# A change to a kernel

A Trainium2 kernel in raw Bass. Each change is traced through the code before it is run; then its result is given, and at the end why.

## The inputs

From the reference program:

~~~python
kernel_name = 'mk_cond_seq_d2_seqx_r8_9f6b7b'
~~~

The reference program's inputs, by name, type and shape:

~~~text
x: float32 [128, 32, 128]
cond_1024: float32 [128, 128]
L0_cond_Wqkv: float32 [128, 384]
L0_cond_bqkv: float32 [384]
L0_cond_Wproj: float32 [128, 128]
L0_cond_bproj: float32 [128]
L0_cond_W1: float32 [128, 512]
L0_cond_b1: float32 [512]
L0_cond_W2: float32 [512, 128]
L0_cond_b2: float32 [128]
L0_cond_Wt: float32 [128, 768]
L0_cond_bt: float32 [768]
L0_cond_g1: float32 [128]
L0_cond_be1: float32 [128]
L0_cond_g2: float32 [128]
L0_cond_be2: float32 [128]
L1_cond_norm1_w: float32 [128]
L1_cond_film1_w: float32 [128, 256]
L1_cond_film1_b: float32 [256]
L1_cond_q_w: float32 [128, 128]
L1_cond_q_b: float32 [128]
L1_cond_k_w: float32 [128, 128]
L1_cond_k_b: float32 [128]
L1_cond_v_w: float32 [128, 128]
L1_cond_v_b: float32 [128]
L1_cond_proj_w: float32 [128, 128]
L1_cond_proj_b: float32 [128]
L1_cond_norm2_w: float32 [128]
L1_cond_film2_w: float32 [128, 256]
L1_cond_film2_b: float32 [256]
L1_cond_mlp_w1: float32 [128, 512]
L1_cond_mlp_b1: float32 [512]
L1_cond_mlp_w2: float32 [512, 128]
L1_cond_mlp_b2: float32 [128]
~~~

## The kernel

This version passes the check below. Parts that the changes do not touch are left out, as marked.

~~~python
from contextlib import ExitStack
import concourse.bass as bass
from concourse import mybir
F32 = mybir.dt.float32
ALU = mybir.AluOpType
ACT = mybir.ActivationFunctionType
AX_X = mybir.AxisListType.X
P = 128
D = 128
NB = 128
L = 32
H, HD = 16, 8
FF = 512
NC = FF // P
TB = P // L
NT = NB * L // P
TG = 4
NG = NT // TG
GB = TG * TB
GN = TG * P
HQ = 4
VW = HD + 1
# ... lines 23 to 30 stand in the diff
    W_ALL += _n
C_NAMES = [("bt", 6), ("g1", 1), ("be1", 1), ("g2", 1), ("be2", 1), ("bq", 1), ("bk", 1), ("bv", 1), ("b1_0", NC),
           ("n1", 1), ("n2", 1), ("f1b", 2), ("f2b", 2), ("q1b", 1), ("v1b", 1), ("b1_1", NC)]
C_AT, C_ALL = {}, 0
# ... lines 35 to 37 left out
R_NAMES = ["gate0", "gate1", "bproj0", "b2_0", "bproj1", "b2_1"]
def build(nc, x, cond, weights, columns, rows, out):
    with ExitStack() as ctx:
        def sb(name, shape):
            return ctx.enter_context(nc.sbuf_tensor(name, shape, F32))
        def sem(name):
            return ctx.enter_context(nc.semaphore(name))
        gates_d = nc.dram_tensor("gates_scratch", [TB, 2, NT, D], F32, kind="Internal").ap()
        values_d = nc.dram_tensor("values_scratch", [2, P, TG * OW], F32, kind="Internal").ap()
        X = sb("X", [P, NT, D])
        gate = sb("gate", [P, 2, NT, D])
        W = sb("W", [P, W_ALL])
        col = sb("col", [P, C_ALL])
        row = sb("row", [P, len(R_NAMES), D])
# ... lines 52 to 61 stand in the diff
        v_sb, mk, rstd, shift = (sb(n, [P, 2, TG]) for n in ("v_sb", "mk", "rstd", "shift"))
        sqm = sb("sqm", [P, TG])
        xhat = sb("xhat", [P, 2, GN])
        hA, h = sb("hA", [P, 2, GN]), sb("h", [P, 2, GN])
        Qs, Ks = sb("Qs", [P, 2, GN]), sb("Ks", [P, 2, GN])
        Vs = sb("Vs", [P, 2, TG * OW])
        Kx = sb("Kx", [P, 2, HQ, GN])
        Vx = sb("Vx", [P, 2, HQ, GB * HQ * VW])
        smax = sb("smax", [P, 2, TB * HQ])
        Sc = sb("Sc", [P, GN])
        Ss, St = sb("Ss", [P, 2, 2, GN]), sb("St", [P, GN])
# ... lines 73 to 75 left out
        xg, yG = sb("xg", [P, 2, GN]), sb("yG", [P, GN])
        max1, den1, rden1 = sb("max1", [P, TG]), sb("den1", [P, TG]), sb("rden1", [P, TG])
        ssq, squares = sb("ssq", [P, 2, TG]), sb("squares", [P, TG, D])
        eps1 = sb("eps1", [P, 1])
        wqk = sb("wqk", [D, D + 2])
        gT = Kx
# ... lines 82 to 95 stand in the diff
        xhat_ready, hT_ready, hA_ready, h_ready = (
            sem(n) for n in ("xhat_ready", "hT_ready", "hA_ready", "h_ready"))
        xg_ready, y_ready, y_used, x_updated = (
            sem(n) for n in ("xg_ready", "y_ready", "y_used", "x_updated"))
        q_ready, k_ready, v0_ready = sem("q_ready"), sem("k_ready"), sem("v0_ready")
        q_moved, k_moved, v_moved, k_placed = (sem(n) for n in ("q_moved", "k_moved", "v_moved", "k_placed"))
        k_spread = [sem(f"k_spread{i}") for i in range(2)]
        v_stored = [sem(f"v_stored{i}") for i in range(2)]
        v_spread = [sem(f"v_spread{i}") for i in range(2)]
        s_ready, s_copied, pv_done = sem("s_ready"), sem("s_copied"), sem("pv_done")
        smax_ready = [sem(f"smax_ready{i}") for i in range(2)]
        s_shifted = [sem(f"s_shifted{i}") for i in range(2)]
# ... lines 108 to 115 left out
        def w(name, i=0, n=D):
            at = W_AT[name][0] + i * n
            return W[:, at:at + n]
        def c(name, i=0):
            at = C_AT[name][0] + i
            return col[:, at:at + 1]
        def r(name):
            return row[:, R_NAMES.index(name), :]
# ... lines 124 to 127 left out
        def by_seq(ap):
            return ap.rearrange("p (b t) -> p b t", t=L)
        def over_keys(ap):
            return ap.unsqueeze(2).broadcast_to([P, TG, L])
        def wait(eng, s, n):
            if not isinstance(n, int) or n > 0:
                eng.wait_ge(s, n)
        def group_steps(eng, step, first=1, turns=3):
# ... lines 136 to 149 left out
        def x_tile(gg, t):
            if isinstance(gg, int):
                return slice((gg % NG) * TG + t, (gg % NG) * TG + t + 1)
            return bass.ds((gg % NG) * TG + t, 1)
# ... lines 154 to 172 left out
        @block.sync
        def _(sp):
            xv = x.rearrange("(i p) d -> p i d", p=P)
# ... lines 176 to 189 stand in the diff
                sp.wait_ge(v_moved, g + 1)
                wait(sp, v_spread[p], 16 * HQ * (g // 2))
                sp.dma_start(values_d[p], Vs[:, p, :]).then_inc(v_stored[p], 16)
                sp.wait_ge(v_stored[p], 16 * (g // 2 + 1))
                wait(sp, pv_done, 2 * g - 2)
# ... lines 195 to 198 left out
            def spread_gates(i, n, pieces):
                size = NT // pieces
                tiles = slice(n * size, (n + 1) * size)
                wait(sp, gates_in[i], 16 * TB * n)
                for b in range(TB):
# ... lines 204 to 219 stand in the diff
                    sp.wait_ge(k_ready, NG)
                    sp.wait_ge(q_ready, NG)
                    at, up0 = W_AT["Wqkv"][0], W_AT["W1_0"][0]
                    sp.dma_start(W[:, at:at + 2 * D], weights[:, up0:up0 + 2 * D]).then_inc(wup_in, 16)
# ... lines 224 to 236 left out
        def _(pool):
# ... lines 238 to 258 left out
            def subtract_max(g, half):
                hh = 2 * g + half
                pool.wait_ge(smax_ready[1], hh + 1)
                wait(pool, st_ready[1], hh - 1)
                pool.tensor_tensor(by_seq(Ss[:, half, 1, :]), by_seq(Sc[:, :]),
                                   smax[:, 1, :].unsqueeze(2).broadcast_to([P, TB * HQ, L]),
                                   ALU.subtract).then_inc(s_shifted[1], 1)
            def keep(phase, g, p):
                gg = phase * NG + g
                wait(pool, x_updated, gg)
                pool.tensor_tensor(by_tile(xg[:, p, :]), X[:, x_group(g), :], biases(phase), ALU.add).then_inc(xg_ready, 1)
            def add_gated(phase, g):
                gg = phase * NG + g
                pool.wait_ge(y_used, gg + 2)
                at = x_group(g) if isinstance(g, int) else bass.ds((gg + NG) % NG * TG, TG)
# ... lines 274 to 299 stand in the diff
                pool.wait_ge(rstd_ready, gg + 1)
                if isinstance(gg, int) and gg == 2 * NG + 3:
                    pool.wait_ge(hT_ready, gg)
                else:
                    pool.wait_ge(hT_ready, gg - 1)
                at = x_group(gg % NG) if isinstance(gg, int) else bass.ds(gg % NG * TG, TG)
# ... lines 306 to 345 left out
        def _(dve):
            links = [0]
            def link(ins):
                links[0] += 1
                ins.then_inc(dve_pre, 1)
                dve.wait_ge(dve_pre, links[0])
# ... lines 352 to 362 left out
            def row_stats(gg, tiles=range(TG)):
                for t in tiles:
                    last = dve.bn_stats(stats[:, t, :], X[:, x_tile(gg, t), :])
                if tiles[-1] == TG - 1:
                    last.then_inc(stats_done, 1)
# ... lines 368 to 383 left out
            def modulate(gg, p, stats_of=None):
                if stats_of is not None:
                    dve.wait_ge(stats_done, stats_of + 1)
                dve.wait_ge(hT_ready, gg + 1)
                wait(dve, h_ready, gg - 1)
                dve.tensor_tensor(by_seq(hA[:, p, :]), by_seq(hT_ps[:, :]),
                                  A[:, seqs(gg)].unsqueeze(2).broadcast_to([P, GB, L]), ALU.mult).then_inc(hA_ready, 1)
# ... lines 391 to 404 left out
            def row_max(g, half, odd):
                hh = 2 * g + half
                if odd:
                    dve.wait_ge(s_copied, hh + 1)
                else:
                    dve.wait_ge(s_ready, hh + 1)
                dve.tensor_reduce(smax[:, odd, :], by_seq(Sc[:, :] if odd else bank[4][:, :]), AX_X,
                                  ALU.max).then_inc(smax_ready[odd], 1)
            def subtract_max(g, half):
                hh = 2 * g + half
                dve.wait_ge(smax_ready[0], hh + 1)
                wait(dve, st_ready[0], hh - 1)
                dve.tensor_tensor(by_seq(Ss[:, half, 0, :]), by_seq(bank[4][:, :]),
                                  smax[:, 0, :].unsqueeze(2).broadcast_to([P, TB * HQ, L]),
                                  ALU.subtract).then_inc(s_shifted[0], 1)
            def turn(g, half):
                hh = 2 * g + half
                dve.wait_ge(s_shifted[0], hh + 1)
                wait(dve, pt_ready[0], hh)
                dve.transpose(St[:, :], Ss[:, half, 0, :]).then_inc(st_ready[0], 1)
            def shift_scores(g, half):
                row_max(g, half, 0)
# ... lines 427 to 437 stand in the diff
                dve.wait_ge(pv_done, hh + 1)
                dve.reciprocal(rden[:, half, :].unsqueeze(2), o_bank[:, :, HD:VW]).then_inc(rden_ready, 1)
                dve.wait_ge(rden_ready, hh + 1)
                dve.tensor_tensor(On[:, p, 2 * P * half:2 * P * (half + 1)].rearrange("p (n d) -> p n d", d=HD),
                                  o_bank[:, :, 0:HD], rden[:, half, :].unsqueeze(2).broadcast_to([P, 2 * H, HD]),
                                  ALU.mult).then_inc(o_used, 1)
# ... lines 444 to 461 left out
            def move_v1(g, p):
# ... lines 463 to 465 left out
                dve.tensor_tensor(by_tile(Vs[:, p, 0:GN]), by_tile(bank[4][:, :]), biases(2), ALU.add).then_inc(v1_moved, 1)
            def first_stats(gg):
                dve.wait_ge(x_in[gg], 16)
                row_stats(gg)
                dve.wait_ge(stats_done, gg + 1)
# ... lines 471 to 546 stand in the diff
                    gg = phase * NG + g
                    skipped = 0 if phase == 1 else NG
                    if isinstance(g, int) and g == 0:
# ... lines 550 to 595 left out
            for half in range(2):
                dve.wait_ge(y_ready, 4 * NG + half)
                lo, hi = 2 * half, 2 * half + 2
                dve.tensor_tensor(X[:, NT - TG + lo:NT - TG + hi, :], by_tile(bank[6 + half][:, :])[:, lo:hi, :],
                                  by_tile(xg[:, 1, :])[:, lo:hi, :], ALU.add).then_inc(x_updated, 1)
# ... lines 601 to 612 stand in the diff
                    act.wait_ge(rstd_ready, gg + 1)
                    if isinstance(gg, int) and gg == 3 * NG + 3:
                        act.wait_ge(hT_ready, gg)
                    else:
                        wait(act, hT_ready, gg - 1)
                for t in tiles:
                    last = act.activation(xhat[:, p, P * t:P * (t + 1)], X[:, x_tile(gg, t), :], ACT.Identity,
                                          bias=shift[:, p, t:t + 1], scale=rstd[:, p, t:t + 1])
                if tiles[-1] == TG - 1:
                    last.then_inc(xhat_ready, 1)
# ... lines 623 to 648 stand in the diff
                    act.activation(PT[:, n, :], turned[:, :], ACT.Exp).then_inc(pt_ready[n], 1)
            def move_o(g, p):
                act.wait_ge(ot_ready, g + 1)
                act.activation(OTs[:, p, :], ot_bank(g)[:, :], ACT.Copy).then_inc(ot_moved, 1)
            def gelus(m, p, chunks=range(NC)):
                for n in chunks:
                    if not (isinstance(m, int) and m == 0 and n < 2):
                        act.wait_ge(u_ready, NC * m + n + 1)
# ... lines 657 to 685 stand in the diff
                    copy_scores(g + 1, 0)
                else:
                    apply(g + 3, 1 - p)
                exps(g, 1)
# ... lines 690 to 742 left out
        def _(pe):
            pe.wait_ge(consts_ready, 1)
            pe.wait_ge(cond_in, 16)
            pe.transpose(bank[1][:, 0:NB], c_tok[:, :], ident[:, :]).then_inc(condT_ready, 1)
            def rows_T(gg, p):
                pe.wait_ge(xhat_ready, gg + 1)
                wait(pe, hA_ready, gg)
# ... lines 750 to 768 stand in the diff
                for n in chunks:
                    wait(pe, g_ready, NC * (m - 1) + n + 1)
                    last = pe.matmul(bank[2 + n][:, :], w(f"W1_{phase // 2}", n), h[:, p, :], start=True, stop=True)
                    last.then_inc(u_ready, 3 if isinstance(m, int) and m == 0 and n == 2 else 1)
            def queries0(g, p):
                pe.wait_ge(h_ready, g + 1)
                wait(pe, v_moved, g)
                pe.matmul(bank[2][:, :], w("Wqkv", 0), h[:, p, :], start=True, stop=True).then_inc(q_ready, 1)
            def keys0(g, p):
                pe.wait_ge(h_ready, g + 1)
                if isinstance(g, int) and g < 3:
                    wait(pe, k_moved, g)
                else:
# ... lines 782 to 789 stand in the diff
                    last = pe.matmul(to[:, t], h[:, p, P * t:P * (t + 1)], by_r if t % 2 else by_a, start=True, stop=True)
                last.then_inc(v0_ready, 1)
            def wait_scores(g, p, half, k):
                hh = 2 * g + half
                wait(pe, s_shifted[0], hh)
# ... lines 795 to 804 stand in the diff
                        rows_of, at = slice(L * a, L * (a + 1)), rows_at(b, a)
                        last = pe.matmul(bank[4 + odd(b)][at:at + L, P * (b % TB):P * (b % TB + 1)],
                                         Qs[rows_of, p, L * b:L * (b + 1)], Kx[rows_of, p, :, L * b:L * (b + 1)],
                                         start=True, stop=True)
                last.then_inc(s_ready, 1)
            def scores_T(g, half):
# ... lines 811 to 813 left out
                for n in range(GB // 4):
                    at = slice(P * n, P * (n + 1))
                    last = pe.transpose(bank[7][:, at], Ss[:, half, 1, at], ident[:, :])
                last.then_inc(st_ready[1], 1)
            def weigh0(g, p, half, following=None):
# ... lines 819 to 824 left out
                for n in range(HQ):
                    if n == HQ - 1 and following is not None:
                        wait_scores(*following)
                    for b in of_half(half):
                        at = L * (b % TB)
                        from_ = P * (b % TB) + (rows_at(b, n) if odd(b) else L * n)
                        to = (odd_o if odd(b) else even_o)[at:at + L, n]
# ... lines 832 to 834 left out
            def output_T(g, p):
# ... lines 836 to 845 left out
            def project0(g, p):
                pe.wait_ge(ot_moved, g + 1)
                pe.wait_ge(y_used, g + 1)
                for t in range(TG):
# ... lines 850 to 895 stand in the diff
                    scores0(1 - p, 0)
# ... lines 897 to 906 stand in the diff
                    queries0(g + 2, p)
                if last:
                    pe.wait_ge(s_shifted[0], 2 * NG)
                    pe.wait_ge(s_copied, 2 * NG)
                    up(1, 0, 0, (2, 3))
                else:
# ... lines 913 to 919 stand in the diff
            attention0(NG - 1, 1, NG // 2 - 1)
            def down(phase, g, p, y=(y_ps, y_ps)):
                gg, m = phase * NG + g, (phase // 2) * NG + g
# ... lines 923 to 1019 left out
def kernel(x, cond_1024, L0_cond_Wqkv, L0_cond_bqkv, L0_cond_Wproj, L0_cond_bproj, L0_cond_W1, L0_cond_b1,
# ... lines 1021 to 1027 left out
    def heads(m, *order):
        return m.reshape(m.shape[:-1] + (HQ, HQ, HD)).transpose(*range(m.ndim - 1), *(m.ndim - 1 + n for n in order)).reshape(m.shape)
    def chunks(m):
        return m.reshape(-1, P, m.shape[-1]).swapaxes(0, 1).reshape(P, -1)
    wqkv = np.asarray(L0_cond_Wqkv).reshape(D, 3, D)
# ... lines 1033 to 1039 stand in the diff
          "bk": heads(bqkv[1], 0, 2, 1), "bv": bqkv[2], "b1_0": L0_cond_b1, "n1": L1_cond_norm1_w, "n2": L1_cond_norm2_w,
          "f1b": L1_cond_film1_b, "f2b": L1_cond_film2_b, "q1b": L1_cond_q_b, "v1b": L1_cond_v_b,
          "b1_1": L1_cond_mlp_b1}
# ... lines 1043 to 1057 left out
~~~

## The check

Each version is built for the chip and then run in the instruction-level simulator with its race detector on. The run must end, and the outputs must be finite and agree with the reference within bounds. A version can fail by a data race, a semaphore race, a deadlock, NaN or inf, wrong values, a read of memory that it has not written, or a refusal by the build. The simulator fills memory that was never written with NaN and refuses most reads of bytes that still belong to an earlier tile. The race detector takes semaphore waits and drains, with what follows from them, as order. Queue order serves between TensorE's matmuls and transposes, except in the row-tile case below; on another engine it does not order a compute instruction's write after an earlier compute instruction's read, whatever the distance. It also counts as data races, when nothing orders them, two engines on one PSUM bank and 32-partition quadrant, reads included; two matmuls from different row tiles of one tiling mode into one bank and quadrant; and two Pool instructions in which different Q7 cores both read or both write the same 16 partitions, the cores being counted from each operand's start partition. A wait on an engine's compute instruction covers its earlier compute instructions. Most reads of SBUF or PSUM bytes last written under another tensor's name are refused, padding included.

## Change 1, to the kernel above

~~~diff
--- before.py
+++ after.py
@@ -23,8 +23,8 @@
 OW = H * VW
 SCALE0 = HD ** -0.5
 SCALE1 = D ** -0.5
-W_NAMES = [("Wt", 6 * D), ("film1", 2 * D), ("film2", 2 * D), ("Wproj", D), ("v1", D), ("proj1", D),
-           ("Wqkv", 3 * D), ("W1_0", FF), ("W2_0", FF), ("q1T", D), ("k1T", D + 1), ("W1_1", FF), ("W2_1", FF)]
+W_NAMES = [("Wt", 6 * D), ("Wqkv", 3 * D), ("film1", 2 * D), ("film2", 2 * D), ("Wproj", D), ("v1T", D), ("proj1", D),
+           ("W1_0", FF), ("W2_0", FF), ("q1T", D), ("k1T", D + 1), ("W1_1", FF), ("W2_1", FF)]
 W_AT, W_ALL = {}, 0
 for _name, _n in W_NAMES:
     W_AT[_name] = (W_ALL, _n)
@@ -52,10 +52,11 @@
         c_tok, eT, warm = sb("c_tok", [NB, D]), sb("eT", [D, NB]), sb("warm", [P, 1])
         cT, sT = sb("cT", [D, NB]), sb("sT", [D, NB])
         A, B = sb("A", [D, 4 * NB]), sb("B", [D, 4 * NB])
-        t_mul, one_plus = sb("t_mul", [D, NB]), sb("one_plus", [D, 8])
+        t_mul, one_plus = sb("t_mul", [D, NB]), sb("one_plus", [D, 4])
+        ag0, ab0 = sb("ag0", [D, 1]), sb("ab0", [D, 1])
         gate_b = sb("gate_b", [NB, 2 * D])
-        vT, wvp = sb("vT", [D, D]), sb("wvp", [D, D])
-        q_bias, r_mask = sb("q_bias", [D, 1]), sb("r_mask", [D, HQ])
+        wvp = sb("wvp", [D, D])
+        q_bias, r_mask, r_bias = sb("q_bias", [D, 1]), sb("r_mask", [D, HQ]), sb("r_bias", [D, HQ])
         ident, minus_half = sb("ident", [P, P]), sb("minus_half", [P, TG])
         kind = sb("kind", [P, 3, 4 * NG])
         stats, mv = sb("stats", [P, TG, 6]), sb("mv", [P, TG, 3])
@@ -82,14 +83,17 @@
         bank = [ctx.enter_context(nc.psum_tensor(f"bank{i}", [P, 512], F32)) for i in range(8)]
         hT_ps, y_ps = bank[0], bank[1]
         x_in = [sem(f"x_in{i}") for i in range(5)]
-        cond_in, col_in, row_in, wt_in, wrest_in, wmlp_in, wup_in = (sem(n) for n in ("cond_in", "col_in", "row_in", "wt_in", "wrest_in", "wmlp_in", "wup_in"))
+        cond_in, col_in, row_in, wt_in, wt01_in, wqkv_in, wrest_in, wmlp_in, wup_in = (sem(n) for n in ("cond_in", "col_in", "row_in", "wt_in", "wt01_in", "wqkv_in", "wrest_in", "wmlp_in", "wup_in"))
         consts_ready, zeros_ready = sem("consts_ready"), sem("zeros_ready")
         exp_c, dve_pre = sem("exp_c"), sem("dve_pre")
         condT_ready, ct_ready = sem("condT_ready"), sem("ct_ready")
+        film_act, film_copied, film_chain = sem("film_act"), sem("film_copied"), sem("film_chain")
+        half_xhat, half_T, half_A, half_h, half_q, half_q_moved, half_k, half_k_moved, k2_ready = (
+            sem(n) for n in ("half_xhat", "half_T", "half_A", "half_h", "half_q", "half_q_moved", "half_k", "half_k_moved", "k2_ready"))
         film_ready, gate_ready, ab_ready = sem("film_ready"), sem("gate_ready"), sem("ab_ready")
         gates_stored = sem("gates_stored")
         gates_in = [sem(f"gates_in{i}") for i in range(2)]
-        fold_ready, fold_copied, rows_ready = sem("fold_ready"), sem("fold_copied"), sem("rows_ready")
+        fold_ready, rows_ready = sem("fold_ready"), sem("rows_ready")
         wqk_ready, wqk_copied = sem("wqk_ready"), sem("wqk_copied")
         stats_done, mv_done, v_ready, rstd_ready = sem("stats_done"), sem("mv_done"), sem("v_ready"), sem("rstd_ready")
         pool_chain, dve_chain = sem("pool_chain"), sem("dve_chain")
@@ -176,14 +180,16 @@
             ov = out.rearrange("(i p) d -> p i d", p=P)
             sp.dma_start(c_tok[:, :], cond).then_inc(cond_in, 16)
             sp.dma_start(X[:, 0:TG, :], xv[:, 0:TG, :]).then_inc(x_in[0], 16)
-            lo, hi = W_AT["Wt"][0], W_AT["Wproj"][0]
-            sp.dma_start(W[:, lo:hi], weights[:, lo:hi]).then_inc(wt_in, 16)
-            for g in range(1, 4):
+            lo, mid, hi = W_AT["Wt"][0], W_AT["Wt"][0] + 2 * D, W_AT["Wqkv"][0]
+            sp.dma_start(W[:, lo:mid], weights[:, lo:mid]).then_inc(wt01_in, 16)
+            sp.dma_start(X[:, TG:2 * TG, :], xv[:, TG:2 * TG, :]).then_inc(x_in[1], 16)
+            sp.dma_start(W[:, mid:hi], weights[:, mid:hi]).then_inc(wt_in, 16)
+            for g in range(2, 4):
                 sp.dma_start(X[:, TG * g:TG * (g + 1), :], xv[:, TG * g:TG * (g + 1), :]).then_inc(x_in[g], 16)
             sp.dma_start(X[:, 4 * TG:, :], xv[:, 4 * TG:, :]).then_inc(x_in[4], 16)
             def spread_k(g, p):
                 sp.wait_ge(k_moved, g + 1)
-                sp.wait_ge(s_ready, 2 * g - 2)
+                wait(sp, s_ready, 2 * g - 2)
                 for r in range(HQ):
                     sp.dma_start(Kx[r:P:HQ, p, r, :], Ks[r:P:HQ, p, :]).then_inc(k_spread[p], 16)
             def spread_v(g, p):
@@ -204,16 +210,18 @@
                     sp.dma_start(gate[L * b:L * (b + 1), i, tiles, :].rearrange("p t d -> p (t d)"),
                                  gates_d[b:b + 1, i, tiles, :].rearrange("o t d -> o (t d)")
                                  .broadcast_to([L, size * D])).then_inc(gates_in[i], 16)
+            sp.wait_ge(zeros_ready, 2)
+            spread_v(0, 0)
+            spread_k(1, 1)
             sp.wait_ge(gate_ready, 1)
             for b in range(TB):
                 sp.dma_start(gates_d[b].rearrange("i t d -> t i d"),
                              gate_b[b:NB:TB, :].rearrange("t (i d) -> t i d", i=2)).then_inc(gates_stored, 16)
-            sp.wait_ge(zeros_ready, 1)
-            spread_v(0, 0)
-            sp.wait_ge(gates_stored, 16 * TB)
-            spread_gates(0, 0, NG)
             for g in range(1, NG):
                 spread_v(g, g % 2)
+                if g == 1:
+                    sp.wait_ge(gates_stored, 16 * TB)
+                    spread_gates(0, 0, NG)
                 if g < NG - 1:
                     spread_k(g + 1, (g + 1) % 2)
                 if g == NG - 2:
@@ -274,26 +282,66 @@
                 pool.tensor_tensor(by_tile(yG[:, :]), by_tile(yG[:, :]), gate[:, phase, at, :], ALU.mult).then_inc(xg_ready, 1)
                 pool.wait_ge(xg_ready, gg + 1)
                 pool.tensor_tensor(X[:, at, :], X[:, at, :], by_tile(yG[:, :]), ALU.add).then_inc(x_updated, 1)
-            pool.memset(Vx[:, :, :, :], 0.0).then_inc(zeros_ready, 1)
+            def add_shift_half(half):
+                if half == 0:
+                    pool.wait_ge(ab_ready, 1)
+                    pool.wait_ge(half_A, 1)
+                else:
+                    pool.wait_ge(hA_ready, 1)
+                at, of = slice(GN // 2 * half, GN // 2 * (half + 1)), slice(GB // 2 * half, GB // 2 * (half + 1))
+                pool.tensor_tensor(by_seq(h[:, 0, at]), by_seq(hA[:, 0, at]),
+                                   B[:, of].unsqueeze(2).broadcast_to([P, GB // 2, L]),
+                                   ALU.add).then_inc(half_h if half == 0 else h_ready, 1)
+            def film0_rest():
+                at, scale, shift_by = slice(NB, 2 * NB), xg[:, 0, NB:2 * NB], xg[:, 0, 0:NB]
+                pool.tensor_scalar(t_mul[:, :], scale, one_plus[:, 1:2], c("be2"), ALU.add, ALU.mult)
+                pool.tensor_scalar(A[:, at], scale, one_plus[:, 1:2], c("g2"), ALU.add, ALU.mult)
+                pool.tensor_scalar(B[:, at], shift_by, c("bt", 3), None, ALU.add).then_inc(film_chain, 1)
+                pool.wait_ge(film_chain, 1)
+                pool.tensor_tensor(B[:, at], B[:, at], t_mul[:, :], ALU.add).then_inc(ab_ready, 1)
+            def film1():
+                pool.wait_ge(film_copied, 3)
+                for phase, (n_, f) in ((2, ("n1", "f1b")), (3, ("n2", "f2b"))):
+                    at = slice(phase * NB, (phase + 1) * NB)
+                    scale, shift_by = (xg[:, 1, (2 * phase - 4 + n) * NB:(2 * phase - 3 + n) * NB] for n in range(2))
+                    pool.tensor_scalar(A[:, at], scale, one_plus[:, phase:phase + 1], c(n_), ALU.add, ALU.mult)
+                    last = pool.tensor_scalar(B[:, at], shift_by, c(f, 1), None, ALU.add)
+                last.then_inc(ab_ready, 1)
+            def fold():
+                pool.wait_ge(film_copied, 4)
+                pool.tensor_copy(wvp[:, :], yG[:, 0:D]).then_inc(x_updated, 1)
+                pool.tensor_tensor(r("bproj0"), yG[:, D:2 * D], r("bproj0"), ALU.add)
+                pool.tensor_tensor(r("bproj1"), yG[:, 2 * D:3 * D], r("bproj1"), ALU.add).then_inc(rows_ready, 1)
+            pool.memset(Vx[:, 0, :, :], 0.0).then_inc(zeros_ready, 1)
+            pool.memset(Kx[:, 1, :, :], 0.0)
             power(0, 0)
+            add_shift_half(0)
+            add_shift_half(1)
             power(1, 1)
-            pool.wait_ge(ab_ready, 1)
-            add_shift(0, 0)
+            pool.wait_ge(film_copied, 2)
+            pool.wait_ge(row_in, 16)
+            pool.tensor_tensor(gate_b[:, :], xg[:, 0, 2 * NB:4 * NB], row[:, 0:2, :].rearrange("p i d -> p (i d)"),
+                               ALU.add).then_inc(gate_ready, 1)
+            film0_rest()
             add_shift(1, 1)
+            subtract_max(0, 0)
+            film1()
             power(2, 0)
-            pool.memset(yG[:, :], 0.0).then_inc(x_updated, 1)
-            subtract_max(0, 0)
             def attention0(g, p):
                 first = isinstance(g, int) and g == 0
                 if not first:
                     power(g + 3, 1 - p)
                 subtract_max(g, 1)
+                if first:
+                    pool.wait_ge(k2_ready, 2)
                 add_shift(g + 2, p, 0, g)
                 if first:
                     power(3, 1)
                 if known(g, 0, NG - 1):
                     subtract_max(g + 1, 0)
-                if not first:
+                if first:
+                    fold()
+                else:
                     pool.wait_ge(gates_in[0], 16 * TB * g)
                     add_gated(0, g - 1)
             def scale_rows(gg, p):
@@ -427,11 +475,30 @@
                 subtract_max(g, half)
                 row_max(g, half, 1)
                 turn(g, half)
-            def place_k(g):
-                dve.wait_ge(k_moved, g + 1)
+            def place_k_low(half):
+                dve.wait_ge(k2_ready, half + 1)
+                at, k_ps = slice(GN // 2 * half, GN // 2 * (half + 1)), bank[5][:, GN // 2:GN] if half == 0 else bank[6][:, 0:GN // 2]
                 for r in (0, 1):
-                    last = dve.tensor_scalar(Kx[:, g, r, :], Ks[:, g, :], r_mask[:, r:r + 1], None, ALU.mult)
+                    last = dve.tensor_scalar(Kx[:, 0, r, at], k_ps, c("bk"), r_mask[:, r:r + 1], ALU.add, ALU.mult)
                 last.then_inc(k_placed, 1)
+            def apply_first(gg):
+                dve.wait_ge(pool_chain, gg + 2)
+                for t in range(TG):
+                    last = dve.tensor_scalar(xhat[:, gg, P * t:P * (t + 1)], X[:, x_tile(gg, t), :].rearrange("p t d -> p (t d)"),
+                                             mk[:, gg, t:t + 1], rstd[:, gg, t:t + 1], ALU.add, ALU.mult)
+                    if gg == 0 and t == TG // 2 - 1:
+                        last.then_inc(half_xhat, 1)
+                last.then_inc(xhat_ready, 1)
+            def modulate_half(half):
+                at, of = slice(GN // 2 * half, GN // 2 * (half + 1)), slice(GB // 2 * half, GB // 2 * (half + 1))
+                if half == 0:
+                    dve.wait_ge(film_act, 2)
+                    dve.wait_ge(half_T, 1)
+                else:
+                    dve.wait_ge(hT_ready, 1)
+                dve.tensor_tensor(by_seq(hA[:, 0, at]), by_seq((hT_ps if half == 0 else y_ps)[:, at]),
+                                  A[:, of].unsqueeze(2).broadcast_to([P, GB // 2, L]),
+                                  ALU.mult).then_inc(half_A if half == 0 else hA_ready, 1)
             o_bank = bank[6][:, 0:2 * OW].rearrange("p (n w) -> p n w", w=VW)
             def normalise(g, p, half):
                 hh = 2 * g + half
@@ -471,76 +538,55 @@
                 aggregate(gg, gg % 2, True)
             dve.wait_ge(condT_ready, 1)
             dve.tensor_copy(cT[:, :], bank[1][:, 0:NB]).then_inc(ct_ready, 1)
-            first_stats(0)
+            dve.wait_ge(col_in, 16)
+            for n, (name, i) in enumerate((("bt", 1), ("bt", 4), ("f1b", 0), ("f2b", 0))):
+                last = dve.tensor_scalar(one_plus[:, n:n + 1], c(name, i), 1.0, None, ALU.add)
+            link(last)
+            dve.tensor_scalar(ag0[:, :], c("g1"), one_plus[:, 0:1], None, ALU.mult)
+            dve.tensor_scalar(ab0[:, :], c("be1"), one_plus[:, 0:1], c("bt", 0), ALU.mult, ALU.add)
+            dve.tensor_scalar(r_bias[:, :], r_mask[:, :], c("bk"), None, ALU.mult)
+            dve.tensor_scalar(q_bias[:, :], c("bq"), SCALE0, None, ALU.mult).then_inc(film_chain, 1)
             dve.wait_ge(exp_c, 1)
             link(dve.tensor_scalar(sT[:, :], eT[:, :], 1.0, None, ALU.add))
             link(dve.reciprocal(eT[:, :], sT[:, :]))
+            first_stats(0)
             dve.tensor_tensor(sT[:, :], cT[:, :], eT[:, :], ALU.mult).then_inc(y_used, 1)
-            dve.wait_ge(col_in, 16)
-            for n, (name, i) in enumerate((("bt", 1), ("bt", 4), ("f1b", 0), ("f2b", 0))):
-                dve.tensor_scalar(one_plus[:, n:n + 1], c(name, i), 1.0, None, ALU.add)
-            link(dve.tensor_scalar(q_bias[:, :], c("bq"), SCALE0, None, ALU.mult))
-            dve.wait_ge(x_in[1], 16)
-            row_stats(1)
-            def film0(phase, g_, be, sh):
-                dve.wait_ge(film_ready, phase + 1)
-                at = slice(phase * NB, (phase + 1) * NB)
-                scale_ps = bank[6 + phase][:, NB:2 * NB]
-                shift_ps = bank[6 + phase][:, 0:NB]
-                link(dve.tensor_scalar(t_mul[:, :], scale_ps, one_plus[:, phase:phase + 1], c(be), ALU.add, ALU.mult))
-                dve.tensor_scalar(A[:, at], scale_ps, one_plus[:, phase:phase + 1], c(g_), ALU.add, ALU.mult)
-                dve.scalar_tensor_tensor(out=B[:, at], in0=shift_ps, scalar=c("bt", sh), in1=t_mul[:, :],
-                                         op0=ALU.add, op1=ALU.add).then_inc(ab_ready, 1)
-            dve.wait_ge(stats_done, 2)
-            aggregate(1, 1, True)
-            film0(0, "g1", "be1", 0)
-            dve.wait_ge(ab_ready, 1)
-            modulate(0, 0)
-            dve.wait_ge(row_in, 16)
-            dve.wait_ge(film_ready, 2)
-            dve.tensor_tensor(gate_b[:, 0:D], bank[4][:, 0:D], r("gate0"), ALU.add)
-            dve.tensor_tensor(gate_b[:, D:2 * D], bank[4][:, D:2 * D], r("gate1"), ALU.add).then_inc(gate_ready, 1)
+            apply_first(0)
+            modulate_half(0)
+            dve.tensor_tensor(B[:, 0:NB], bank[5][:, 0:NB], t_mul[:, :], ALU.add).then_inc(ab_ready, 1)
+            modulate_half(1)
+            first_stats(1)
+            place_k_low(0)
+            apply_first(1)
+            row_max(0, 0, 0)
+            subtract_max(0, 0)
             modulate(1, 1)
-            film0(1, "g2", "be2", 3)
+            row_max(0, 0, 1)
+            turn(0, 0)
+            place_k_low(1)
             first_stats(2)
-            place_k(0)
-            shift_scores(0, 0)
-            place_k(1)
-            def film1():
-                dve.wait_ge(film_ready, 3)
-                for phase, (n_, f) in ((2, ("n1", "f1b")), (3, ("n2", "f2b"))):
-                    at = slice(phase * NB, (phase + 1) * NB)
-                    scale_ps = bank[3][:, (2 * phase - 4) * NB:(2 * phase - 3) * NB]
-                    shift_ps = bank[3][:, (2 * phase - 3) * NB:(2 * phase - 2) * NB]
-                    dve.tensor_scalar(A[:, at], scale_ps, one_plus[:, phase:phase + 1], c(n_), ALU.add, ALU.mult)
-                    last = dve.tensor_scalar(B[:, at], shift_ps, c(f, 1), None, ALU.add)
-                last.then_inc(ab_ready, 1)
             def attention0(g, p):
-                first = isinstance(g, int) and g == 0
-                last = isinstance(g, int) and g == NG - 1
-                if not first:
-                    normalise(g - 1, 1 - p, 1)
+                if isinstance(g, int) and g == 0:
+                    shift_scores(0, 1)
+                    normalise(0, 0, 0)
+                    first_stats(3)
+                    modulate(2, 0)
+                    shift_scores(1, 0)
+                    dve.wait_ge(x_in[4], 16)
+                    row_stats(4)
+                    dve.wait_ge(stats_done, 5)
+                    aggregate(4, 0, True)
+                    return
+                normalise(g - 1, 1 - p, 1)
                 shift_scores(g, 1)
                 modulate(g + 2, p)
-                if first:
-                    dve.wait_ge(x_in[4], 16)
-                    first_stats(3)
-                    film1()
-                    dve.wait_ge(fold_ready, 1)
-                    dve.tensor_copy(vT[:, :], y_ps[:, 0:D]).then_inc(fold_copied, 1)
                 row_stats(g + 4)
                 normalise(g, p, 0)
-                if not last:
+                if not (isinstance(g, int) and g == NG - 1):
                     shift_scores(g + 1, 0)
                 dve.wait_ge(stats_done, g + 5)
-                if not first:
-                    dve.wait_ge(rows_ready, 1)
-                    update(0, g - 1, 1 - p)
-                else:
-                    dve.wait_ge(fold_ready, 2)
-                    dve.tensor_copy(wvp[:, :], y_ps[:, D:2 * D])
-                    dve.tensor_tensor(r("bproj0"), y_ps[:, 2 * D:3 * D], r("bproj0"), ALU.add)
-                    dve.tensor_tensor(r("bproj1"), y_ps[:, 3 * D:4 * D], r("bproj1"), ALU.add).then_inc(rows_ready, 1)
+                dve.wait_ge(rows_ready, 1)
+                update(0, g - 1, 1 - p)
                 aggregate(g + 4, p, True)
             def mlp(phase):
                 def step(g, p):
@@ -601,12 +647,13 @@
         @block.scalar
         def _(act):
             act.dma_start(col[:, :], columns).then_inc(col_in, 16)
-            lo, hi = W_AT["Wproj"][0], W_AT["W1_0"][0]
-            act.dma_start(W[:, lo:hi], weights[:, lo:hi]).then_inc(wrest_in, 16)
             act.wait_ge(consts_ready, 1)
             act.activation(warm[:, :], minus_half[:, 0:1], ACT.Exp)
+            lo, mid, hi = W_AT["Wqkv"][0], W_AT["film1"][0], W_AT["W1_0"][0]
+            act.dma_start(W[:, lo:mid], weights[:, lo:mid]).then_inc(wqkv_in, 16)
             act.wait_ge(ct_ready, 1)
             act.activation(eT[:, :], cT[:, :], ACT.Exp, scale=-1.0).then_inc(exp_c, 1)
+            act.dma_start(W[:, mid:hi], weights[:, mid:hi]).then_inc(wrest_in, 16)
             act.dma_start(row[:, :, :], rows.unsqueeze(0).broadcast_to([P, len(R_NAMES), D])).then_inc(row_in, 16)
             def apply(gg, p, tiles=range(TG)):
                 if tiles[0] == 0:
@@ -623,26 +670,43 @@
             def move_q(g, p):
                 act.wait_ge(q_ready, g + 1)
                 act.activation(Qs[:, p, :], bank[2][:, :], ACT.Identity, bias=q_bias[:, :], scale=SCALE0).then_inc(q_moved, 1)
-            def place_k(g):
-                act.wait_ge(k_moved, g + 1)
+            def move_q_half(half):
+                at = slice(GN // 2 * half, GN // 2 * (half + 1))
+                act.wait_ge(half_q if half == 0 else q_ready, 1)
+                act.activation(Qs[:, 0, at], bank[2][:, at], ACT.Identity, bias=q_bias[:, :],
+                               scale=SCALE0).then_inc(half_q_moved if half == 0 else q_moved, 1)
+            def place_k_high(half):
+                at = slice(GN // 2 * half, GN // 2 * (half + 1))
+                act.wait_ge(half_k if half == 0 else k_ready, 1)
                 for r in (2, 3):
-                    last = act.activation(Kx[:, g, r, :], Ks[:, g, :], ACT.Copy, scale=r_mask[:, r:r + 1])
-                last.then_inc(k_placed, 1)
+                    last = act.activation(Kx[:, 0, r, at], bank[3][:, at], ACT.Identity, bias=r_bias[:, r:r + 1],
+                                          scale=r_mask[:, r:r + 1])
+                last.then_inc(half_k_moved if half == 0 else k_moved, 1)
+            def film0():
+                act.wait_ge(film_chain, 1)
+                act.wait_ge(film_ready, 1)
+                act.activation(t_mul[:, :], bank[6][:, 0:NB], ACT.Identity, bias=ab0[:, :], scale=c("be1")).then_inc(film_act, 1)
+                act.activation(A[:, 0:NB], bank[6][:, 0:NB], ACT.Identity, bias=ag0[:, :], scale=c("g1")).then_inc(film_act, 1)
+            def copy_film(n, to, from_):
+                act.wait_ge(film_ready, n)
+                act.activation(to, from_, ACT.Copy).then_inc(film_copied, 1)
             def move_k(g, p):
                 act.wait_ge(k_ready, g + 1)
                 act.activation(Ks[:, p, :], bank[3][:, :], ACT.Identity, bias=c("bk")).then_inc(k_moved, 1)
             def move_v(g, p):
                 act.wait_ge(v0_ready, g + 1)
                 vs = Vs[:, p, :].rearrange("p (n w) -> p n w", w=VW)
-                act.activation(vs[:, :, 0:HD], bank[2][:, :].rearrange("p (n d) -> p n d", d=HD),
+                v_ps = bank[6] if isinstance(g, int) and g == 0 else bank[2]
+                act.activation(vs[:, :, 0:HD], v_ps[:, :].rearrange("p (n d) -> p n d", d=HD),
                                ACT.Copy).then_inc(v_moved, 1)
             def copy_scores(g, half):
                 act.wait_ge(s_ready, 2 * g + half + 1)
                 wait(act, s_shifted[1], 2 * g + half)
                 act.activation(Sc[:, :], bank[5][:, :], ACT.Copy).then_inc(s_copied, 1)
-            def exps(g, half):
+            def exps(g, half, parts=(0, 1)):
                 hh = 2 * g + half
-                for n, turned in enumerate((St, bank[7])):
+                for n in parts:
+                    turned = (St, bank[7])[n]
                     act.wait_ge(st_ready[n], hh + 1)
                     if n == 0:
                         wait(act, pv_done, hh)
@@ -657,29 +721,43 @@
                     bias = c("b1_0" if m_layer[0] == 0 else "b1_1", n)
                     act.activation(gT[:, p, n, :], bank[2 + n][:, :], ACT.Gelu, bias=bias).then_inc(g_ready, 1)
             m_layer = [0]
-            apply(0, 0)
-            act.wait_ge(ab_ready, 1)
+            act.wait_ge(zeros_ready, 1)
+            act.activation(Vx[:, 1, :, :], Vx[:, 0, :, :], ACT.Copy).then_inc(zeros_ready, 1)
+            film0()
+            act.wait_ge(xhat_ready, 1)
             act.dma_start(W[:, hi:], weights[:, hi:]).then_inc(wmlp_in, 16)
-            apply(1, 1)
-            move_q(0, 0)
-            move_k(0, 0)
-            place_k(0)
+            copy_film(2, xg[:, 0, 0:2 * NB], bank[7][:, 0:2 * NB])
+            copy_film(2, xg[:, 0, 2 * NB:4 * NB], bank[4][:, 0:2 * NB])
+            move_q_half(0)
+            place_k_high(0)
             move_v(0, 0)
+            copy_scores(0, 0)
+            move_q_half(1)
+            place_k_high(1)
+            copy_film(3, xg[:, 1, :], y_ps[:, :])
+            exps(0, 0, (0,))
             move_k(1, 1)
-            copy_scores(0, 0)
-            move_q(1, 1)
-            apply(2, 0)
+            exps(0, 0, (1,))
             def attention0(g, p):
-                first = isinstance(g, int) and g == 0
                 last = isinstance(g, int) and g == NG - 1
+                if isinstance(g, int) and g == 0:
+                    copy_scores(0, 1)
+                    move_q(1, 1)
+                    apply(2, 0)
+                    move_v(1, 1)
+                    exps(0, 1)
+                    copy_scores(1, 0)
+                    act.wait_ge(fold_ready, 1)
+                    act.activation(yG[:, 0:3 * D], y_ps[:, 0:3 * D], ACT.Copy).then_inc(film_copied, 1)
+                    apply(3, 1)
+                    move_k(2, 0)
+                    move_q(2, 0)
+                    return
                 copy_scores(g, 1)
                 exps(g, 0)
-                if first:
-                    place_k(1)
-                else:
-                    if isinstance(g, int) and g == NG - 2:
-                        act.wait_ge(wup_in, 16)
-                    move_o(g - 1, 1 - p)
+                if isinstance(g, int) and g == NG - 2:
+                    act.wait_ge(wup_in, 16)
+                move_o(g - 1, 1 - p)
                 if not last:
                     move_v(g + 1, 1 - p)
                     apply(g + 3, 1 - p, (0, 1))
@@ -750,19 +828,28 @@
                 for t in range(TG):
                     last = pe.transpose(hT_ps[:, P * t:P * (t + 1)], xhat[:, p, P * t:P * (t + 1)], ident[:, :])
                 last.then_inc(hT_ready, 1)
+            for n in range(24):
+                pe.transpose(bank[7][:, 0:P], ident[:, :], ident[:, :])
             pe.wait_ge(y_used, 1)
+            pe.wait_ge(wt01_in, 16)
+            pe.matmul(bank[6][:, 0:NB], w("Wt", 1), sT[:, :], start=True, stop=True)
+            pe.matmul(bank[5][:, 0:NB], w("Wt", 0), sT[:, :], start=True, stop=True).then_inc(film_ready, 1)
+            for half in range(2):
+                if half == 0:
+                    pe.wait_ge(half_xhat, 1)
+                else:
+                    pe.wait_ge(xhat_ready, 1)
+                for t in (2 * half, 2 * half + 1):
+                    at = slice(P * t, P * (t + 1))
+                    last = pe.transpose((hT_ps if half == 0 else y_ps)[:, at], xhat[:, 0, at], ident[:, :])
+                last.then_inc(half_T if half == 0 else hT_ready, 1)
             pe.wait_ge(wt_in, 16)
-            for n, i in enumerate((0, 1)):
-                last = pe.matmul(bank[6][:, n * NB:(n + 1) * NB], w("Wt", i), sT[:, :], start=True, stop=True)
-            last.then_inc(film_ready, 1)
-            rows_T(0, 0)
             for n, i in enumerate((3, 4)):
                 pe.matmul(bank[7][:, n * NB:(n + 1) * NB], w("Wt", i), sT[:, :], start=True, stop=True)
             for n, i in enumerate((2, 5)):
                 last = pe.matmul(bank[4][:, n * D:(n + 1) * D], sT[:, :], w("Wt", i), start=True, stop=True)
             last.then_inc(film_ready, 1)
-            rows_T(1, 1)
-            pe.wait_ge(wrest_in, 16)
+            pe.wait_ge(wqkv_in, 16)
             def up(phase, g, p, chunks=range(NC)):
                 m = (phase // 2) * NG + g
                 pe.wait_ge(h_ready, phase * NG + g + 1)
@@ -782,8 +869,12 @@
                     wait(pe, ot_moved, g - 2)
                 pe.matmul(bank[3][:, :], w("Wqkv", 1), h[:, p, :], start=True, stop=True).then_inc(k_ready, 1)
             def values0(g, p):
-                pe.wait_ge(q_moved, g + 1)
-                to = bank[2][:, :].rearrange("p (n t m f) -> p t n m f", n=HQ, t=TG, m=HQ)
+                if isinstance(g, int) and g == 0:
+                    pe.wait_ge(h_ready, 1)
+                    pe.wait_ge(film_act, 2)
+                else:
+                    pe.wait_ge(q_moved, g + 1)
+                to = (bank[6] if isinstance(g, int) and g == 0 else bank[2])[:, :].rearrange("p (n t m f) -> p t n m f", n=HQ, t=TG, m=HQ)
                 by_r = w("Wqkv", 2).rearrange("p (r a f) -> p r a f", r=HQ, a=HQ)
                 by_a = w("Wqkv", 2).rearrange("p (r a f) -> p a r f", r=HQ, a=HQ)
                 for t in range(TG):
@@ -795,10 +886,7 @@
                 wait(pe, s_copied, hh)
                 if half == 0:
                     pe.wait_ge(q_moved, g + 1)
-                    if isinstance(g, int) and g < 2:
-                        pe.wait_ge(k_placed, 2 * (g + 1))
-                    else:
-                        pe.wait_ge(k_spread[p], 16 * HQ * k)
+                    pe.wait_ge(k_spread[p], 16 * HQ * (k + p))
             def scores0(p, half):
                 for b in in_turns(half):
                     for a in range(HQ):
@@ -850,46 +938,70 @@
                     last = pe.matmul(y_ps[:, P * t:P * (t + 1)], OTs[:, p, P * t:P * (t + 1)], w("Wproj"),
                                      start=True, stop=True)
                 last.then_inc(y_ready, 1)
-            queries0(0, 0)
-            keys0(0, 0)
-            values0(0, 0)
-            keys0(1, 1)
-            wait_scores(0, 0, 0, 0)
-            scores0(0, 0)
-            queries0(1, 1)
-            wait_scores(0, 0, 1, 0)
+            def first_qk(half):
+                at = slice(GN // 2 * half, GN // 2 * (half + 1))
+                pe.wait_ge(half_h if half == 0 else h_ready, 1)
+                pe.matmul(bank[2][:, at], w("Wqkv", 0), h[:, 0, at], start=True, stop=True).then_inc(half_q if half == 0 else q_ready, 1)
+                pe.matmul(bank[3][:, at], w("Wqkv", 1), h[:, 0, at], start=True, stop=True).then_inc(half_k if half == 0 else k_ready, 1)
+                k_ps = bank[5][:, GN // 2:GN] if half == 0 else bank[6][:, 0:GN // 2]
+                pe.matmul(k_ps, w("Wqkv", 1), h[:, 0, at], start=True, stop=True).then_inc(k2_ready, 1)
             def film1():
-                pe.wait_ge(k_moved, 2)
+                pe.wait_ge(wrest_in, 16)
                 for m, name in enumerate(("film1", "film2")):
                     for n in range(2):
-                        last = pe.matmul(bank[3][:, (2 * m + n) * NB:(2 * m + n + 1) * NB], w(name, n), cT[:, :],
+                        last = pe.matmul(y_ps[:, (2 * m + n) * NB:(2 * m + n + 1) * NB], w(name, n), cT[:, :],
                                          start=True, stop=True)
                 last.then_inc(film_ready, 1)
-            def fold(at):
-                if at == 0:
-                    pe.transpose(y_ps[:, 0:D], w("v1"), ident[:, :]).then_inc(fold_ready, 1)
-                else:
-                    pe.wait_ge(fold_copied, 1)
-                    pe.matmul(y_ps[:, D:2 * D], vT[:, :], w("proj1"), start=True, stop=True)
-                    pe.matmul(y_ps[:, 2 * D:3 * D], c("bv").broadcast_to([D, D]), w("Wproj"), start=True, stop=True)
-                    pe.matmul(y_ps[:, 3 * D:4 * D], c("v1b").broadcast_to([D, D]), w("proj1"), start=True,
-                              stop=True).then_inc(fold_ready, 1)
+            def fold():
+                pe.wait_ge(film_copied, 3)
+                pe.matmul(y_ps[:, 0:D], w("v1T"), w("proj1"), start=True, stop=True)
+                pe.matmul(y_ps[:, D:2 * D], c("bv").broadcast_to([D, D]), w("Wproj"), start=True, stop=True)
+                pe.matmul(y_ps[:, 2 * D:3 * D], c("v1b").broadcast_to([D, D]), w("proj1"), start=True,
+                          stop=True).then_inc(fold_ready, 1)
+            pe.wait_ge(ab_ready, 1)
+            first_qk(0)
+            values0(0, 0)
+            pe.wait_ge(half_q_moved, 1)
+            pe.wait_ge(half_k_moved, 1)
+            pe.wait_ge(k_placed, 1)
+            pe.wait_ge(film_copied, 2)
+            scores0(0, 0)
+            rows_T(1, 1)
+            pe.wait_ge(v_moved, 1)
+            first_qk(1)
+            film1()
+            keys0(1, 1)
             def attention0(g, p, k):
-                first = isinstance(g, int) and g == 0
                 last = isinstance(g, int) and g == NG - 1
+                if isinstance(g, int) and g == 0:
+                    scores_T(0, 0)
+                    pe.wait_ge(q_moved, 1)
+                    pe.wait_ge(k_moved, 1)
+                    pe.wait_ge(k_placed, 2)
+                    pe.wait_ge(s_shifted[0], 1)
+                    pe.wait_ge(s_copied, 1)
+                    scores0(0, 1)
+                    queries0(1, 1)
+                    pe.wait_ge(v_spread[0], 16 * HQ)
+                    weigh0(0, 0, 0)
+                    values0(1, 1)
+                    scores_T(0, 1)
+                    wait_scores(1, 1, 0, 0)
+                    scores0(1, 0)
+                    rows_T(2, 0)
+                    fold()
+                    weigh0(0, 0, 1, (1, 1, 1, 0))
+                    keys0(2, 0)
+                    queries0(2, 0)
+                    rows_T(3, 1)
+                    return
                 scores0(p, 1)
                 scores_T(g, 0)
-                if first:
-                    rows_T(2, 0)
-                    film1()
-                else:
-                    output_T(g - 1, 1 - p)
+                output_T(g - 1, 1 - p)
                 if not last:
                     values0(g + 1, 1 - p)
                 else:
                     pe.wait_ge(wmlp_in, 16)
-                if first:
-                    fold(0)
                 pe.wait_ge(v_spread[p], 16 * HQ * (k + 1))
                 weigh0(g, p, 0, None if last else (g + 1, 1 - p, 0, k + p))
                 if not last:
@@ -897,10 +1009,7 @@
                 if last:
                     project0(g - 1, 1 - p)
                 scores_T(g, 1)
-                if first:
-                    fold(1)
-                    pe.wait_ge(ab_ready, 3)
-                elif not last:
+                if not last:
                     project0(g - 1, 1 - p)
                 if known(g, 0, NG - 2):
                     keys0(g + 2, p)
@@ -913,7 +1022,7 @@
                     rows_T(g + 3, 1 - p)
                 weigh0(g, p, 1, None if last else (g + 1, 1 - p, 1, k + p))
             attention0(0, 0, 0)
-            pe.wait_ge(rows_ready, 1)
+            pe.wait_ge(film_copied, 4)
             with pe.Fori(0, 3) as i:
                 attention0(i * 2 + 1, 1, i)
                 attention0(i * 2 + 2, 0, i + 1)
@@ -1033,7 +1142,7 @@
     bqkv = np.asarray(L0_cond_bqkv).reshape(3, D)
     bt = np.asarray(L0_cond_bt).reshape(6, D)
     ws = {"Wt": L0_cond_Wt, "film1": L1_cond_film1_w, "film2": L1_cond_film2_w, "Wproj": L0_cond_Wproj,
-          "v1": L1_cond_v_w, "proj1": L1_cond_proj_w, "Wqkv": np.concatenate([heads(wqkv[:, 0], 0, 2, 1), heads(wqkv[:, 1], 0, 2, 1), heads(wqkv[:, 2], 1, 0, 2)], axis=1), "W1_0": L0_cond_W1,
+          "v1T": np.asarray(L1_cond_v_w).T, "proj1": L1_cond_proj_w, "Wqkv": np.concatenate([heads(wqkv[:, 0], 0, 2, 1), heads(wqkv[:, 1], 0, 2, 1), heads(wqkv[:, 2], 1, 0, 2)], axis=1), "W1_0": L0_cond_W1,
           "W2_0": chunks(np.asarray(L0_cond_W2)), "q1T": np.asarray(L1_cond_q_w).T, "k1T": np.concatenate([np.asarray(L1_cond_k_w).T, np.asarray(L1_cond_k_b)[:, None]], axis=1), "W1_1": L1_cond_mlp_w1,
           "W2_1": chunks(np.asarray(L1_cond_mlp_w2))}
     cs = {"bt": bt, "g1": L0_cond_g1, "be1": L0_cond_be1, "g2": L0_cond_g2, "be2": L0_cond_be2, "bq": heads(bqkv[0], 0, 2, 1),
~~~

### Trace

1. Hunks in order.
 - Weights: `Wqkv` moves after `Wt`; `v1` becomes `v1T`.
 - SBUF: `ag0`, `ab0`, `r_bias` are added, `vT` goes, `one_plus` shrinks to 4 columns.
 - Semaphores: `wt01_in`, `wqkv_in`, `film_act`, `film_copied`, `film_chain`, the `half_*` set and `k2_ready` are added; `fold_copied` goes.
 - Sync: loads are split, `zeros_ready` is awaited at 2, group 1 of K goes through `spread_k(1, 1)`.
 - Pool: `add_shift_half`, `film0_rest`, `film1`, `fold`; memsets of `Vx[:, 0]` and `Kx[:, 1]`; `gate_b` is written here.
 - DVE: `place_k_low`, `apply_first`, `modulate_half`, a new prologue and a new first attention turn.
 - ACT: `film0`, `copy_film`, `place_k_high`, `move_q_half`, group 0 of V from bank 6.
 - PE: 24 warm-up transposes into bank 7, halves of group 0 in banks 0 to 6, film1 and fold in `y_ps`, k_spread at `16 * HQ * (k + p)`.
 - Host: `v1T` is the transposed matrix.

2. Loads. `W[:, lo:mid]` covers Wt blocks 0 and 1, awaited by `wt01_in`; blocks 2 to 5 by `wt_in`; Wqkv by `wqkv_in`; film1 to proj1 by `wrest_in` ahead of film1. x_in[1] to x_in[4] each get one load. `lo, mid, hi` on ACT ends with `hi` at W1_0, and the wmlp load starts there. These agree.

3. Film 0 for phase 0. PE puts the scale in `bank[6][:, 0:NB]` and the shift in `bank[5][:, 0:NB]`, then film_ready is 1. DVE links one_plus, writes ag0, ab0, r_bias and q_bias, and the last increments `film_chain` to 1. ACT waits film_chain 1 and film_ready 1, then computes be1*scale + ab0 and g1*scale + ag0, which equals the old formula. DVE adds `bank[5][:, 0:NB]` and t_mul after `film_act` 2. Closed.

4. Half path. Does a half of xhat, hT or h get read early? `half_xhat` rises on tile 1, xhat_ready on tile 3. PE transposes halves into banks 0 and 1. `modulate_half` waits half_T, then hT_ready 1. Pool waits ab_ready 1 and half_A, then hA_ready 1. `first_qk(0)` waits half_h; `values0(0, 0)` waits h_ready 1. Bank 1 was last read for cT, and y_used 1 comes from a later DVE instruction, so it covers that read. The exact `pool_chain` count behind `pool_chain, gg + 2` lies in left-out lines.

5. Banks 5 and 6. `first_qk(0)` writes bank 5 columns 256 to 511 after ab_ready 1, which follows DVE's read of that bank. Scores write bank 5 after `k_placed` 1, and banks 4 and 7 after `film_copied` 2. values0 writes bank 6 after film_act 2. `first_qk(1)` reuses bank 6 after v_moved 1, and weigh0 follows k_placed 2. Scores half 1 wait s_shifted[0] 1 and s_copied 1. No bank conflict.

6. Kx and Vx. ACT and DVE write all four rows of `Kx[:, 0]` directly, and the mask leaves zeros. `Kx[:, 1]` is zeroed by a Pool memset with no increment of its own. Is the DMA in spread_k(1, 1) after it? It waits k_moved 2, which needs k_ready 2, thus h_ready 2, raised by Pool's `add_shift(1, 1)`, after the memset; a wait on an engine's compute instruction covers its earlier compute instructions. `Vx[:, 1]` is copied by ACT and zeros_ready is 2 before spread_v. Closed.

7. k_spread counts. g=1: p=1, k=0 gives 1 turn, from spread_k(1, 1). g=2: p=0, k=1 gives 1, from spread_k(2, 0). g=3: p=1, k=1 gives 2. All agree.

8. `film0_rest` on Pool. It writes `t_mul`, then `A[:, at]`, then
 `pool.tensor_scalar(B[:, at], shift_by, c("bt", 3), None, ALU.add).then_inc(film_chain, 1)`, then `pool.wait_ge(film_chain, 1)`, then
 `pool.tensor_tensor(B[:, at], B[:, at], t_mul[:, :], ALU.add)`.
 Which increment meets the wait? film_chain has two: DVE's on q_bias and this Pool one. Before film0_rest Pool waited `film_copied, 2`. ACT raises that only after `film0()`, which itself waited film_chain 1. So DVE's increment is already in, and the semaphore reads 1 before Pool's B instruction even issues. The wait for 1 passes at once; only 2 would show B written.

9. Does anything else order that pair? The addition reads `B[:, at]` from the instruction directly before it, and t_mul from three before, and also writes B over it. No other wait stands between, and no drain. Could Pool's queue order serve? The check grants queue order only to TensorE and names waits and drains as order. The Trainium skill says that consecutive Pool instructions are no barrier between Q7 cores; here each core reads its own partitions, so that warning does not itself bite. Yet completion, meaning data landed in SBUF, gates only whatever waits on the semaphore. The code's habit agrees: `add_gated` waits on xg_ready between its product and its sum. The suspicion stands: B is read and overwritten, and t_mul read, with no order to their writes.

10. Is it instead a semaphore race? DVE's increment is ordered before Pool's through ACT and film_copied. ACT's own wait for 1 is passed before Pool can increment. So each wait for 1 is met by one known increment, DVE's. The fault shows as unordered accesses of B, not an ambiguous count.

11. Remaining places. ab_ready goes 1 (DVE), 2 and 3 (Pool); Pool waited for 1 first, so the counts are ordered. Pool's t_mul write follows DVE's read through ab_ready 1. film1 on PE writes y_ps after h_ready 1, hence after modulate_half(1). fold waits film_copied 3 before reusing y_ps. Pool's fold reads yG after film_copied 4, and update waits rows_ready 1. apply(2, 0) overwrites `xhat[:, 0]` after hT_ready 1, apply(3, 1) after hT_ready 2. DVE rewrites mk only after its hT_ready waits, which imply apply_first is done. film1 on Pool has no dependent pair.

12. Weighing: no cycle of waits appears in the printed order, apart from the unseen pool_chain count. The one firm fault is in film0_rest: the wait meant to hold the final B addition is already met by DVE's increment, on every schedule. The forecast is a data race on `B[:, NB:2 * NB]`, met in the prologue; a semaphore race is the second possibility.

Verdict before the run: it fails with a data race (chance of passing: 12 in 100).

### Result

The version failed with a data race.

~~~text
RaceCondition: Single-core race (core 0)
READ(B) without proper synchronization with prior op WRITE(B) which is Pool instruction #20, but this READ is only synchronized with Pool instructions through #15.
Prior Instruction I-285 :  PL TensorScalarPtr out=[dt.float32@B_set+128:[[512, 128], [1, 128]]] in=[dt.float32@xg_set:[[1024, 128], [1, 128]], dt.float32@col_set+3:[[29, 128], [1, 1]]] op0=AluOpType.add reverse0=False op1=AluOpType.bypass reverse1=False apply_transpose=False is_tensor_scalar_addr=False is_scalar_tensor_tensor=False is_tensor_tensor_scan=False negate_second_output=False  update:S[film_chain]++1
Current Instruction I-287 :  PL TensorTensor wait:S[film_chain]>=1 out=[dt.float32@B_set+128:[[512, 128], [1, 128]]] in=[dt.float32@B_set+128:[[512, 128], [1, 128]], dt.float32@t_mul_set:[[128, 128], [1, 128]]] op=AluOpType.add  update:S[ab_ready]++1
~~~

## Trying a fix

Steps 8 and 9 found this: I-285 is the `B[:, at]` write, I-287 the final addition, and its `S[film_chain]>=1` is already met by the DVE increment. The repair must make Pool wait for the second increment, its own.

~~~diff
--- before.py
+++ after.py
@@ -298,5 +298,5 @@
                 pool.tensor_scalar(A[:, at], scale, one_plus[:, 1:2], c("g2"), ALU.add, ALU.mult)
                 pool.tensor_scalar(B[:, at], shift_by, c("bt", 3), None, ALU.add).then_inc(film_chain, 1)
-                pool.wait_ge(film_chain, 1)
+                pool.wait_ge(film_chain, 2)
                 pool.tensor_tensor(B[:, at], B[:, at], t_mul[:, :], ALU.add).then_inc(ab_ready, 1)
             def film1():
~~~

Only two increments of film_chain are printed, DVE's and then Pool's, ordered through ACT and `film_copied`. A wait for 2 therefore needs I-285, and covers the earlier t_mul write. ACT's wait for 1 is passed before Pool increments, so no ambiguous count or deadlock arises. The risk lies in faults hidden behind the first, chiefly the `pool_chain` count in `apply_first` and waits in left-out helpers. A pass is more likely than not. Chance of passing: 77 in 100.

The patched version passed the check.

The run confirms that a wait for 2 orders the B pair for the check; it does not show what a chip does, since the patched version was not run on one. It finds none of the hidden faults that the forecast feared. The patch cures the fault, adds no order beyond what the addition needs, and gives up nothing of the change. Giving DVE's increment and ACT's wait a semaphore of their own would serve too.

## Why change 1 failed

On Pool, a read after a write of the same engine needs a drain or a wait that can be met only once the write, or a later compute instruction of that engine, has completed; the rule comes from the check and the message. Before the change, DVE's `film0` closed the `t_mul` pair with `link`, and one `scalar_tensor_tensor` wrote B without reading it back.

On the chip each Q7 core reads the partitions it wrote itself, and the Trainium skill ("GPSIMD Engine Reference") reports stale reads where a different core wrote them, so harm is unclear (not run).

The trace in hindsight. Steps 8 and 9 decided it, and step 10 rightly ruled out an ambiguous count. The result confirms the B pair; `t_mul`, also unprotected by the wait for 1, appears in the message only as an operand and is not reported as racing, and the patched version covers it. The `pool_chain` count in step 4 rested on left-out lines; the patched version, which leaves it unchanged and passed, settles it for the check. Step 12's second possibility, a semaphore race, did not occur.

To carry over. When a semaphore that an engine uses to wait for its own earlier instruction is also raised elsewhere, count the increments that can be in without that instruction's; a threshold that those can meet does not order the wait after it.
